# A change to a kernel

A Trainium2 kernel in raw Bass. Each change is traced through the code before it is run; then its result is given, and at the end why.

## The inputs

From the reference program:

~~~python
kernel_name = 'mk_adaln_ffn_d2_seqx_r4_87d449'
~~~

The reference program's inputs, by name, type and shape:

~~~text
x: float32 [64, 64, 1024]
cond_128: float32 [64, 128]
fside_S_0: float32 [64]
L0_cond_weight: float32 [64, 16, 9]
L0_cond_c_weight: float32 [64, 128]
L0_ffn_weight: float32 [1024, 1024]
L1_cond_W0: float32 [128, 128]
L1_cond_b0: float32 [128]
L1_cond_W1: float32 [128, 128]
L1_cond_b1: float32 [128]
L1_cond_W2: float32 [128, 8]
L1_cond_b2: float32 [8]
L1_cond_weight: float32 [8, 64, 64, 1]
L1_cond_bias_k: float32 [8, 64]
L1_ffn_W: float32 [1024, 1024]
L1_ffn_b: float32 [1024]
L1_ffn_A: float32 [1024, 32]
L1_ffn_Bmat: float32 [32, 1024]
L1_ffn_LiMEs: float32 [8, 32]
~~~

## The kernel

This version passes the check below. Parts that the changes do not touch are left out, as marked.

~~~python
from contextlib import ExitStack
import numpy as np
import concourse.bass as bass
from concourse import mybir
F32 = mybir.dt.float32
F16 = mybir.dt.float16
BF16 = mybir.dt.bfloat16
U32 = mybir.dt.uint32
I32 = mybir.dt.int32
ALU = mybir.AluOpType
ACT = mybir.ActivationFunctionType
AX = mybir.AxisListType
RMAX = bass.bass_isa.ReduceOp.absmax
P = 128
B, CH, L = 64, 64, 1024
GRP, CG = 4, 16
TAPS = 9
PH = 8
MB = L // PH
NT = B // 2
NL = L // P
HALF = L // 2
NK, HID = 8, 128
R, E = 32, 8
NTOK = B * CH
NANCH = NTOK // 2
NJ = NANCH // P
ZW = 64 + R + E
QMAX = 127.0
MAGIC = 12582912.0
EXPMASK = 0x7F800000
TOP = 13
def program(nc, x, cond, fside, w_conv, w_ctx, w_q, mlp_w0, mlp_b0, mlp_w1, mlp_b1, mlp_w2, mlp_b2,
            mix_w, mix_b, w_ffn, b_ffn, w_a, w_b, limes, out):
    ctx = ExitStack()
    with ctx:
        ctx.enter_context(nc.allow_non_contiguous_dma(reason="small weights"))
        def sb(name, shape, dt):
            return ctx.enter_context(nc.sbuf_tensor(name, shape, dt))
        sems = {}
        def sem(name):
            if name not in sems:
                sems[name] = ctx.enter_context(nc.semaphore(name))
            return sems[name]
# ... lines 45 to 49 left out
        x2_cols = stage[:, NTOK:NTOK + 2 * L].bitcast(F16).rearrange("p (s h c t) -> p s h c t", s=2, h=2, c=NL)
        xb = stage[:, NTOK + 2 * L:NTOK + 4 * L].rearrange("p (s l) -> p s l", s=2)
        wqT = sb("wqT", [P, PH, L], BF16)
        mixT = sb("mixT", [P, NT, P], F32)
        mixb_all = sb("mixb_all", [P, NT, P], F32)
        kw = mixb_all[0:NK, :, :].rearrange("k a t -> k (a t)").rearrange("k (o i) -> k o i", o=CH)
        x_in = sb("x_in", [P, 4, L], F32)
        x_blk = sb("x_blk", [P, 4, 2, PH, CG], F32)
        x_ph = sb("x_ph", [P, 2, GRP, MB + 1], F32)
        yb = sb("yb", [P, 8, MB], F32)
        yv = sb("yv", [P, 8, MB], F32)
        yq = sb("yq", [P, 8, MB], BF16)
        yqT = sb("yqT", [P, PH, P], BF16)
        f16 = sb("f16", [P, L], F16)
        x1 = sb("x1", [P, 2, L], F32)
        u = sb("u", [P, L], F32)
        wsc_b = sb("wsc_b", [P, L], F32)
        bias_b = sb("bias_b", [P, L], F32)
        ident = sb("ident", [P, P], F32)
# ... lines 69 to 97 left out
        z_w = sb("z_w", [P, NL, ZW], F16)
        scal = sb("scal", [P, 16], F32)
        rowmax = sb("rowmax", [P, 8], F32)
        chanmax = sb("chanmax", [8, CG], F32)
        chanmax_rep = sb("chanmax_rep", [8, PH, CG], F32)
        yscale = sb("yscale", [P, 8], F32)
        yinv = sb("yinv", [P, 8], F32)
        tok_junk = sb("tok_junk", [P, CG], F32)
        tok_scale = sb("tok_scale", [P, 4], F32)
        x1max = sb("x1max", [P, 1], F32)
        x1max_all = sb("x1max_all", [P, 1], F32)
        pool_turn = sb("pool_turn", [1, 2], F32)
        bound = sb("bound", [P, 2], F32)
        t_pair = sb("t_pair", [P, 4, 2], F32)
        t_all = sb("t_all", [P, NT, 2], F32)
        z_lo = sb("z_lo", [R + E, P], F32)
        limes_nat = sb("limes_nat", [E, R], F32)
        limesT = sb("limesT", [R, E], F32)
        b_rank = sb("b_rank", [R, L], F32)
# ... lines 117 to 127 left out
        ps = ctx.enter_context(nc.psum_tensor("ps", [P, 8 * 512], F32))
        def bank(n, k=1):
            return ps[:, n * 512:(n + k) * 512]
        ps_ph, ps_conv, ps_acc, ps_mix, ps_tr, ps_small = bank(0), bank(1, 2), bank(3, 2), bank(5), bank(6), bank(7)
        ps_trb = ps_tr.bitcast(BF16)
        x2_dram = nc.dram_tensor("x2_scratch", [NT, P, 2 * L], F16, kind="Internal").ap()
        xb_dram = nc.dram_tensor("xb_scratch", [NT, P, L], F32, kind="Internal").ap()
        def mix_bank(n, e):
            return bank(n)[e * CH:(e + 1) * CH, :].rearrange("p (o t) -> p o t", t=NT)
        def mix_block(n, e):
            return mixT[e * CH:(e + 1) * CH, :, e * CH + 16 * n:e * CH + 16 * n + 16].rearrange("p t o -> p o t")
        x_t = x.rearrange("(t b) c l -> t (b c) l", b=2)
        out_t = out.rearrange("(t b) c l -> t (b c) l", b=2)
        block = ctx.enter_context(nc.Block())
        def at(i, c, k=1, d=0):
            return i * (4 * k) + (k * c + d)
        def wait(eng, name, val):
            if not isinstance(val, int) or val > 0:
                eng.wait_ge(sem(name), val)
        def bodies(eng, body):
            for t in range(-1, 4):
                body(0, t, lambda o, t=t: 0 <= t + o < NT)
            n = NT // 4 - 2
            with eng.Fori(0, n) as i:
                for c in range(4, 8):
                    body(i, c, lambda o: True)
            for t in range(NT - 4, NT + 3):
                body(n, t - 4 * n, lambda o, t=t: 0 <= t + o < NT)
        @block.sync
        def _(sp):
            sp.dma_start(w_conv_nat[:, :, :], w_conv).then_inc(sem("conv_w_loaded"), 16)
            sp.dma_start(cond_nat[:, :], cond).then_inc(sem("cond_loaded"), 16)
            sp.dma_start(w_ctx_nat[:, :], w_ctx).then_inc(sem("cond_loaded"), 16)
            sp.dma_start(x_in[:, 0, :], x_t[0]).then_inc(sem("x_loaded0"), 16)
            for a in range(2):
                sp.dma_start(wq_nat.rearrange("p (a l) -> p a l", a=NL)[:, 4 * a:4 * a + 4, :],
                             w_q.rearrange("(a p) l -> p a l", p=P)[:, 4 * a:4 * a + 4, :]).then_inc(sem(f"wq_loaded{a}"), 16)
            for t in range(1, 4):
                sp.dma_start(x_in[:, t, :], x_t[t]).then_inc(sem(f"x_loaded{t}"), 16)
            sp.dma_start(w_nat, w_ffn.rearrange("(a p) l -> p a l", p=P)).then_inc(sem("w_loaded"), 16)
            sp.wait_ge(sem("conv_wT_ready"), 2)
            sp.wait_ge(sem("conv_w_zeroed"), 1)
            for p in range(PH):
                v = (p + 4) % PH
                sp.dma_start(conv_w[p * CG:(p + 1) * CG, :, v:v + TAPS, :], conv_wT[:, :, :, :]).then_inc(sem("conv_w_ready"), 16)
            def step(i, c, load=True, xb_out=True, x2_out=True):
                if load:
                    wait(sp, "x1_ready", at(i, c, 2, -6))
                    sp.dma_start(x_in[:, c % 4, :], x_t[at(i, c)]).then_inc(sem(f"x_loaded{c % 4}"), 16)
                if xb_out:
                    wait(sp, "xb_ready", at(i, c, 1, -3))
                    sp.dma_start(xb_dram[at(i, c, 1, -4)], xb[:, c % 2, :]).then_inc(sem(f"xb_saved{c % 2}"), 16)
                if x2_out:
                    wait(sp, "lo_ready", at(i, c, 2, -10))
                    sp.dma_start(x2_dram[at(i, c, 1, -6)],
                                 x2_cols[:, c % 2].rearrange("p h c t -> p (h c t)")).then_inc(sem(f"x2_saved{c % 2}"), 16)
            for c in range(4):
                step(1, c, x2_out=c >= 2)
            with sp.Fori(2, NT // 4) as i:
                for c in range(4):
                    step(i, c)
            for c in range(6):
                step(NT // 4, c, load=False, xb_out=c < 4)
            for s in range(2):
                sp.wait_ge(sem(f"x2_saved{s}"), 16 * (NT // 2))
                sp.wait_ge(sem(f"xb_saved{s}"), 16 * (NT // 2))
            def fetch(i, c):
                wait(sp, "h_ready", at(i, c, 1, -3))
                sp.dma_start(x2_in[:, c % 4].rearrange("p h c t -> p (h c t)"), x2_dram[at(i, c)]).then_inc(sem(f"x2_loaded{c % 4}"), 16)
                wait(sp, "out_ready", at(i, c, 2, -6))
                sp.dma_start(xb_in[:, c % 4, :], xb_dram[at(i, c)]).then_inc(sem(f"xb_loaded{c % 4}"), 16)
            for c in range(4):
                fetch(0, c)
            with sp.Fori(1, NT // 4) as i:
                for c in range(4):
                    fetch(i, c)
        @block.tensor
        def _(pe):
# ... lines 206 to 219 left out
            pe.wait_ge(sem("mlp_loaded"), 16 * 6)
            mm(ps_mix[:, 0:B], mw0[:, :], condT[:, :], start=True, stop=True).then_inc(sem("mlp_psum"), 1)
            pe.wait_ge(sem("h_act"), 1)
            mm(ps_mix[:, 64:64 + B], mw1[:, :], h0[:, :], start=True, stop=True).then_inc(sem("mlp_psum"), 1)
            pe.wait_ge(sem("h_act"), 2)
            mm(ps_mix[0:B, 128:128 + NK], h1[:, :], mw2[:, :], start=True, stop=True).then_inc(sem("mlp_psum"), 1)
            pe.wait_ge(sem("att_ready"), 1)
            tr(ps_mix[0:NK, 192:192 + B], att[:, :], ident[0:B, 0:B]).then_inc(sem("mlp_psum"), 1)
# ... lines 228 to 272 left out
            def phases(i, c, s):
                if s == 0:
                    wait(pe, "blk_ready", at(i, c, 1, 1))
                    wait(pe, "ph_ready", at(i, c, 4, 0))
                else:
                    wait(pe, "ph_ready", at(i, c, 4, 2))
                bk = ps_ph.rearrange("p (q m) -> p q m", q=4)
                for m in range(4):
                    last = tr(bk[:, :, m * 32:(m + 1) * 32], x_blk[:, m, s].rearrange("p e c -> p (e c)"), ident[:, :])
                last.then_inc(sem("ph_psum"), 1)
            def conv(i, c):
                wait(pe, "ph_ready", at(i, c, 4, 4))
                wait(pe, "yb_ready", at(i, c))
                for g in range(GRP):
                    o = ps_conv[:, g * 2 * MB:(g + 1) * 2 * MB]
                    w = conv_w[:, g].rearrange("p v c -> p (v c)")
                    xg = x_ph[:, g % 2, g // 2:GRP:2, :]
                    mm(o, w[:, P:2 * P], xg[:, :, 0:MB], start=True, stop=False)
                    last = mm(o, w[:, 0:P], xg[:, :, 1:MB + 1], start=False, stop=True)
                last.then_inc(sem("conv_ready"), 1)
            def max_rows(i, c):
                wait(pe, "rowmax_ready", at(i, c, 1, 1))
                wait(pe, "z_ready", at(i, c, 1, -2))
                tr(ps_small[0:8, 0:P], rowmax[:, :], ident[:, :]).then_inc(sem("rowmaxT_ready"), 1)
            def max_back(i, c):
                wait(pe, "chanmax_ready", at(i, c, 1, 1))
                mm(ps_small[:, 128:136], chanmax_rep[:, :, :].rearrange("p a c -> p (a c)"), ident[0:8, 0:8], start=True, stop=True)
                mm(ps_small[:, 144:144 + CG], set_rows[:, :], chanmax[:, :], start=True, stop=True).then_inc(sem("max_psum"), 1)
            def tokens_out(i, c):
                wait(pe, "yq_ready", at(i, c, 1, 1))
                for s in range(8):
                    last = tr(ps_trb[:, s * P:(s + 1) * P], yq[:, s, :], identb[:, :])
                last.then_inc(sem("yqT_psum"), 1)
            def int_product(i, c, h):
                wait(pe, "yqT_ready", at(i, c, 1, 1))
                wait(pe, "f_ready", at(i, c, 2, h - 1))
                for p in range(PH):
                    last = mm(ps_acc[:, h * HALF:(h + 1) * HALF], yqT[:, p, :], wqT[:, p, h * HALF:(h + 1) * HALF],
                              start=p == 0, stop=p == PH - 1)
                last.then_inc(sem("acc_ready"), 1)
            def mix(i, c, h):
                wait(pe, "x1_ready", at(i, c, 2, 1 + h))
                wait(pe, "u_ready", at(i, c, 2, h))
                for k in range(4):
                    ck = 4 * h + k
                    last = mm(ps_mix[:, k * P:(k + 1) * P], x1[:, c % 2, ck * P:(ck + 1) * P], mixT[:, at(i, c), :],
                              start=True, stop=True)
                last.then_inc(sem("mix_ready"), 1)
            def rank(i, c):
                wait(pe, "lo_ready", at(i, c, 2, 2))
                steps = at(i, c, 1, 3)
                wait(pe, "tok_scale_ready", min(steps, NT) if isinstance(steps, int) else steps)
                for k in range(NL):
                    mm(ps_small[0:ZW, 256:384], z_w[:, k, :], x2_cols[:, c % 2, 0, k, :], start=k == 0, stop=False, skip_group_check=True)
                for k in range(NL):
                    last = mm(ps_small[0:R + E, 256:384], z_w[:, k, 0:R + E], x2_cols[:, c % 2, 1, k, :],
                              start=False, stop=k == NL - 1, skip_group_check=True)
                last.then_inc(sem("z_psum"), 1)
            def body(i, c, on):
                if on(0):
                    conv(i, c)
                if on(-3):
                    rank(i, c - 3)
                if on(1):
                    phases(i, c + 1, 0)
                if on(0):
                    max_rows(i, c)
                if on(-2):
                    mix(i, c - 2, 0)
                if on(0):
                    max_back(i, c)
                if on(-1):
                    int_product(i, c - 1, 0)
                if on(-2):
                    mix(i, c - 2, 1)
                if on(1):
                    phases(i, c + 1, 1)
                if on(-1):
                    int_product(i, c - 1, 1)
                if on(0):
                    tokens_out(i, c)
            pe.wait_ge(sem("conv_w_ready"), 16 * PH)
            pe.wait_ge(sem("x_ph_zeroed"), 2)
            pe.wait_ge(sem("z_w_ready"), 1)
            bodies(pe, body)
            ps_h, ps_g = bank(0, 4), bank(4, 4)
            pe.wait_ge(sem("z_ready"), NT)
            anchors = zT.rearrange("p (j a e) -> p j a e", a=P, e=2)
            for j in range(NJ):
                mm(ps_g[:, j * E:(j + 1) * E], anchors[R:R + E, j, :, 1], ident[R:R + E, R:R + E], start=True, stop=True)
                last = mm(ps_g[:, 512 + j * E:512 + (j + 1) * E], anchors[0:R, j, :, 1], limesT[:, :], start=True, stop=True)
            last.then_inc(sem("logits_psum"), 1)
            def dense(i, c):
                wait(pe, f"x2_loaded{c % 4}", i * 16 + 16 * (c // 4 + 1))
                for h in range(2):
                    wait(pe, "out_ready", at(i, c, 2, h - 3))
                    o = ps_h[:, (c % 2) * L + h * HALF:(c % 2) * L + (h + 1) * HALF]
                    for k in range(NL):
                        for n, (a, w) in enumerate(((0, 0), (0, 1), (1, 0))):
                            mm(o, x2_in[:, c % 4, a, k, :], ffn_wT[:, w, k, h * HALF:(h + 1) * HALF],
                               start=k == 0 and n == 0, stop=False)
            def delta(i, c):
                wait(pe, "z_scaled_ready", at(i, c, 1, 1))
                for h in range(2):
                    o = ps_h[:, (c % 2) * L + h * HALF:(c % 2) * L + (h + 1) * HALF]
                    last = mm(o, z_scaled[:, c % 2, :], b_rank[:, h * HALF:(h + 1) * HALF], start=False, stop=True)
                last.then_inc(sem("h_ready"), 1)
# ... lines 380 to 387 left out
            for k in range(4):
                mm(ps_g[0:R, k * 512:(k + 1) * 512], limes_nat[:, :], gateT[:, k * 512:(k + 1) * 512],
                   start=True, stop=True).then_inc(sem("pmix_psum"), 1)
            delta(0, 0)
            delta(0, 1)
# ... lines 393 to 400 left out
        def _(act):
            A = nc.scalar.activation
# ... lines 403 to 416 left out
            A(conv_wT[:, :, 0:8, :].rearrange("p g k o -> p k g o"), ps_conv[0:CG, 0:512].rearrange("p (k g o) -> p k g o", k=8, g=GRP), ACT.Copy).then_inc(sem("conv_wT_ready"), 1)
            A(conv_wT[:, :, 8, :], ps_conv[0:CG, 512:576].rearrange("p (g o) -> p g o", g=GRP), ACT.Copy).then_inc(sem("conv_wT_ready"), 1)
            act.wait_ge(sem("condT_psum"), 1)
            A(condT[:, :], ps_small[:, 0:B], ACT.Copy).then_inc(sem("condT_ready"), 1)
            A(w_ctxT[:, :], ps_small[:, B:B + CH], ACT.Copy).then_inc(sem("w_ctxT_ready"), 1)
            act.wait_ge(sem("w_ctxT_ready"), 1)
            for g in range(GRP):
# ... lines 424 to 431 left out
            act.wait_ge(sem("mlp_psum"), 4)
            A(attT[:, :], ps_mix[0:NK, 192:192 + B], ACT.Copy).then_inc(sem("attT_ready"), 1)
            for o in range(NL + 1):
                if o < NL:
# ... lines 436 to 438 left out
                    A(yv[:, :, :].rearrange("p a b -> p (a b)"), wq_nat[:, o * L:(o + 1) * L], ACT.Identity,
                      scale=wq_inv[:, o:o + 1]).then_inc(sem("wq_scaled"), 1)
                if o >= 1:
                    act.wait_ge(sem("wqT_psum"), o)
                    bk = (ps_tr if (o - 1) % 2 == 0 else ps_ph).bitcast(BF16)
                    A(wqT[:, :, (o - 1) * P:o * P], bk.rearrange("p (e c) -> p e c", e=PH), ACT.Copy).then_inc(sem("wqT_ready"), 1)
            act.wait_ge(sem("wsc_psum"), 1)
            A(wsc_b[:, :], ps_acc, ACT.Copy).then_inc(sem("wsc_ready"), 1)
            for n in (1, 3):
                act.wait_ge(sem("mix_psum"), n + 1)
                for e in range(2):
                    A(mix_block(n, e), mix_bank(n, e), ACT.Copy).then_inc(sem("mixT_ready"), 1)
            act.wait_ge(sem("w_scale_ready"), 2)
            for c in range(NL):
                act.wait_ge(sem("wT_psum"), c + 1)
                bk = ps_conv if c % 2 == 0 else ps_acc
                A(ffn_wT[:, 0, c, :], bk, ACT.Copy, scale=scal[:, 2:3]).then_inc(sem("w_hi_ready"), 1)
            act.wait_ge(sem("limesT_psum"), 1)
            A(limesT[:, :], ps_small[0:R, 0:E], ACT.Copy).then_inc(sem("limesT_ready"), 1)
            def phase_rows(i, c, s):
                wait(act, "ph_psum", at(i, c, 2, s + 1))
                bk = ps_ph.rearrange("p (q m) -> p q m", q=4)
                A(x_ph[0:64, s, :, 0:MB], bk[0:64], ACT.Copy).then_inc(sem("ph_ready"), 1)
                A(x_ph[64:128, s, :, 1:MB + 1], bk[64:128], ACT.Copy).then_inc(sem("ph_ready"), 1)
            def scale_rows(i, c):
                wait(act, "yinv_ready", at(i, c, 1, 1))
                wait(act, "yq_ready", at(i, c))
                for s in range(8):
                    last = A(yv[:, s, :], yb[:, s, :], ACT.Copy, scale=yinv[:, s:s + 1])
                last.then_inc(sem("yv_ready"), 1)
            def tokens_sb(i, c):
                wait(act, "yqT_psum", at(i, c, 1, 1))
                A(yqT[:, :, :].rearrange("m p (s c) -> m s p c", s=8),
                  ps_trb.rearrange("m (s p c) -> m s p c", s=8, p=PH), ACT.Copy).then_inc(sem("yqT_ready"), 1)
            def high(i, c, h):
                wait(act, "u_ready", at(i, c, 2, 1 + h))
                if h == 0:
                    wait(act, "t_ready", at(i, c, 1, 1))
                    if not isinstance(i, int) or 4 * i + c >= 2:
                        wait(act, f"x2_saved{c % 2}", i * 32 + 16 * (c // 2))
                A(x2_cols[:, c % 2, 0, 4 * h:4 * h + 4, :].rearrange("p c t -> p (c t)"), u[:, h * HALF:(h + 1) * HALF],
                  ACT.Copy, scale=t_pair[:, c % 4, 0:1]).then_inc(sem("hi_ready"), 1)
            def rank_low(i, c):
                wait(act, "z_psum", at(i, c, 1, 1))
                A(z_lo[:, :], ps_small[64:ZW, 256:384], ACT.Copy, scale=t_pair[64:ZW, c % 4, 1:2]).then_inc(sem("z_lo_ready"), 1)
            def body(i, c, on):
                if on(-1):
                    tokens_sb(i, c - 1)
                if on(-3):
                    rank_low(i, c - 3)
                if on(1):
                    phase_rows(i, c + 1, 0)
                if on(-2):
                    high(i, c - 2, 0)
                if on(0):
                    scale_rows(i, c)
                if on(1):
                    phase_rows(i, c + 1, 1)
                if on(-2):
                    high(i, c - 2, 1)
            act.wait_ge(sem("x_ph_zeroed"), 2)
            act.wait_ge(sem("z_w_ready"), 1)
            bodies(act, body)
            act.wait_ge(sem("gate_in_ready"), 1)
            A(gate[:, 3], gate[:, 2], ACT.Exp).then_inc(sem("gate_exp_ready"), 1)
            act.wait_ge(sem("gate_in_ready"), 2)
            A(gate[:, 5], gate[:, 5], ACT.Exp, scale=-2.0).then_inc(sem("gate_exp_ready"), 1)
            act.wait_ge(sem("gateT_psum"), 1)
            for s in range(2):
                act.wait_ge(sem(f"x2_saved{s}"), 16 * (NT // 2))
            A(gateT[:, :], bank(4, 4)[0:E, :], ACT.Copy).then_inc(sem("gateT_ready"), 1)
            def store(i, c):
                wait(act, "out_ready", at(i, c, 2, 2))
                act.dma_start(out_t[at(i, c)], o_sb[:, c % 2, :]).then_inc(sem(f"out_saved{c % 2}"), 16)
# ... lines 513 to 515 left out
            for s in range(2):
                act.wait_ge(sem(f"out_saved{s}"), 16 * (NT // 2))
        @block.gpsimd
        def _(pool):
            g = nc.gpsimd
            g.memset(ident[:, :], 0.0).then_inc(sem("ident_zero"), 1)
            g.memset(identb[:, :], 0.0).then_inc(sem("ident_zero"), 1)
            g.memset(set_rows[:, :], 1.0).then_inc(sem("ident_zero"), 1)
            pool.wait_ge(sem("ident_zero"), 3)
            for m in (ident, identb):
                g.affine_select(out=m[:, :], in_=m[:, :], compare_op=ALU.not_equal, fill=1.0, base=0,
                                pattern=[[-1, P]], channel_multiplier=1).then_inc(sem("ident_ready"), 1)
            g.affine_select(out=set_rows[:, :], in_=set_rows[:, :], compare_op=ALU.is_ge, fill=0.0, base=0,
                            pattern=[[1, P]], channel_multiplier=-CG).then_inc(sem("set_rows_half"), 1)
            pool.wait_ge(sem("set_rows_half"), 1)
            g.affine_select(out=set_rows[:, :], in_=set_rows[:, :], compare_op=ALU.is_ge, fill=0.0, base=CG - 1,
                            pattern=[[-1, P]], channel_multiplier=CG).then_inc(sem("ident_ready"), 1)
            for e in range(2):
                g.memset(mixT[e * CH:(e + 1) * CH, :, (1 - e) * CH:(2 - e) * CH], 0.0).then_inc(sem("mixT_zeroed"), 1)
                pool.wait_ge(sem("mixT_zeroed"), e + 1)
            g.memset(conv_w[:, :, :, :], 0.0).then_inc(sem("conv_w_zeroed"), 1)
            pool.wait_ge(sem("conv_w_zeroed"), 1)
            g.memset(x_ph[0:64, :, :, MB:MB + 1], 0.0).then_inc(sem("x_ph_zeroed"), 1)
            pool.wait_ge(sem("x_ph_zeroed"), 1)
            g.memset(x_ph[64:128, :, :, 0:1], 0.0).then_inc(sem("x_ph_zeroed"), 1)
            pool.wait_ge(sem("x_ph_zeroed"), 2)
            pool.wait_ge(sem("w_max_ready"), 2)
            g.partition_all_reduce(scal[:, 8:10], scal[:, 0:2], P, RMAX).then_inc(sem("w_max_all"), 1)
            pool.wait_ge(sem("mix_max_ready"), 1)
            g.partition_all_reduce(scal[:, 10:11], scal[:, 6:7], P, RMAX).then_inc(sem("mix_max_all"), 1)
            def tile_max(i, c):
                wait(pool, "x1max_ready", at(i, c, 1, 1))
                wait(pool, "t_ready", at(i, c))
                g.tensor_tensor(pool_turn[:, 1:2], pool_turn[:, 0:1], pool_turn[:, 0:1], ALU.add)
                g.partition_all_reduce(x1max_all[:, :], x1max[:, :], P, RMAX).then_inc(sem("x1max_all_ready"), 1)
            def with_bias(i, c):
                wait(pool, "x1_ready", at(i, c, 2, 2))
                if not isinstance(i, int) or 4 * i + c >= 2:
                    wait(pool, f"xb_saved{c % 2}", i * 32 + 16 * (c // 2))
                g.tensor_tensor(xb[:, c % 2, :], x1[:, c % 2, :], bias_b[:, :], ALU.add).then_inc(sem("xb_ready"), 1)
            def add_layer0(i, c, h):
                wait(pool, "f_ready", at(i, c, 2, h + 1))
                if h == 0:
                    wait(pool, "mix_ready", at(i, c, 2, -2))
                    wait(pool, "x1max_ready", at(i, c, 1, -1))
                s = slice(h * HALF, (h + 1) * HALF)
                g.tensor_tensor(x1[:, c % 2, s], x_in[:, c % 4, s], f16[:, s], ALU.add).then_inc(sem("x1_ready"), 1)
            def body(i, c, on):
                if on(-2):
                    tile_max(i, c - 2)
                    with_bias(i, c - 2)
                if on(-1):
                    add_layer0(i, c - 1, 0)
                    add_layer0(i, c - 1, 1)
            g.memset(pool_turn[:, :], 0.0).then_inc(sem("pool_turn_ready"), 1)
            pool.wait_ge(sem("pool_turn_ready"), 1)
            pool.wait_ge(sem("bias_loaded"), 16)
            pool.wait_ge(sem("w_lo_ready"), NL)
            bodies(pool, body)
            pool.wait_ge(sem("gmax_ready"), 2)
            g.partition_all_reduce(gmx[:, 2:4], gmx[:, 0:2], P, RMAX).then_inc(sem("gmax_all"), 1)
        @block.vector
        def _(dve):
            v = nc.vector
            chain = [0]
            def link(ins):
                chain[0] += 1
                ins.then_inc(sem("vector_chain"), 1)
                dve.wait_ge(sem("vector_chain"), chain[0])
            dve.wait_ge(sem("ident_ready"), 3)
            v.tensor_reduce(chan_mask[:, :], ident[:, :].rearrange("p (s c) -> p c s", c=CG), AX.X, ALU.add).then_inc(sem("masks_ready"), 1)
            dve.wait_ge(sem("ctx_psum"), 1)
            dve.wait_ge(sem("fside_loaded"), 16 * PH)
            v.tensor_tensor(ybias[:, :, :].rearrange("p b g -> p g b"), ps_small[:, 128:128 + GRP * B].rearrange("p (g b) -> p g b", g=GRP),
                            fside_b[:, :].unsqueeze(2).to_broadcast([P, GRP, B]), ALU.add).then_inc(sem("ybias_ready"), 1)
            dve.wait_ge(sem("mlp_psum"), 3)
            v.tensor_tensor(att[:, :], ps_mix[0:B, 128:128 + NK], mb2_b[:, :], ALU.add).then_inc(sem("att_logits_ready"), 1)
            dve.wait_ge(sem("att_logits_ready"), 1)
            v.tensor_reduce(att_s[:, 0:1], att[:, :], AX.X, ALU.max, negate=True).then_inc(sem("att_logits_ready"), 1)
            dve.wait_ge(sem("att_exp_ready"), 1)
            link(v.tensor_reduce(att_s[:, 1:2], att_e[:, :], AX.X, ALU.add))
# ... lines 597 to 619 left out
            dve.wait_ge(sem("mixb_ready"), 8)
            v.tensor_reduce(scal[:, 6:7], mixT[:, :, :], AX.XY, ALU.max, apply_absolute_value=True).then_inc(sem("mix_max_ready"), 1)
            link(v.tensor_reduce(scal[:, 7:8], mixb_all[:, :, :], AX.XY, ALU.max, apply_absolute_value=True))
            dve.wait_ge(sem("w_loaded"), 16)
            v.tensor_reduce(scal[:, 0:1], stage[:, :], AX.X, ALU.max, apply_absolute_value=True).then_inc(sem("w_max_ready"), 1)
            dve.wait_ge(sem("a_loaded"), 16)
            v.tensor_reduce(scal[:, 1:2], a_nat[:, :, :], AX.XY, ALU.max, apply_absolute_value=True).then_inc(sem("w_max_ready"), 1)
            dve.wait_ge(sem("w_max_all"), 1)
            link(v.tensor_scalar(scal[:, 8:10], scal[:, 8:10], 1e-20, None, ALU.max))
# ... lines 629 to 648 left out
            link(v.tensor_scalar(scal[:, 11:12], scal[:, 10:11], float(CH), None, ALU.mult))
            link(v.tensor_scalar(scal[:, 12:13], scal[:, 7:8], 1e-20, None, ALU.add))
            def blocks(i, c):
                wait(dve, f"x_loaded{c % 4}", i * 16 + 16 * (c // 4 + 1))
                wait(dve, "ph_psum", at(i, c, 2, 0))
                for a in range(4):
                    last = v.transpose(x_blk[:, a].rearrange("p s e c -> p e s c"),
                                       x_in[:, c % 4, a * 256:(a + 1) * 256].rearrange("p (m e) -> p e m", e=PH))
                last.then_inc(sem("blk_ready"), 1)
            def tile_bound(i, c):
                wait(dve, "x1_ready", at(i, c, 2, 2))
                wait(dve, "x1max_all_ready", at(i, c))
                v.tensor_reduce(x1max[:, :], x1[:, c % 2, :], AX.X, ALU.max, apply_absolute_value=True).then_inc(sem("x1max_ready"), 1)
            def conv_bias(i, c):
                wait(dve, "conv_ready", at(i, c, 1, 1))
                wait(dve, "yv_ready", at(i, c))
                v.tensor_tensor(yb[:, :, :].rearrange("p (b g) m -> p b g m", b=2), ps_conv.rearrange("p (g b m) -> p b g m", g=GRP, b=2),
                                ybias[:, bass.ds(at(i, c, 2), 2), :].unsqueeze(3).to_broadcast([P, 2, GRP, MB]), ALU.add).then_inc(sem("yb_ready"), 1)
                wait(dve, "yb_ready", at(i, c, 1, 1))
                v.tensor_reduce(rowmax[:, :], yb[:, :, :], AX.X, ALU.max, apply_absolute_value=True).then_inc(sem("rowmax_ready"), 1)
            def tile_scale(i, c):
                wait(dve, "x1max_all_ready", at(i, c, 1, 1))
                v.tensor_scalar(bound[:, 0:1], x1max_all[:, :], scal[:, 11:12], scal[:, 12:13], ALU.mult, ALU.add).then_inc(sem("bound_ready"), 1)
                wait(dve, "bound_ready", at(i, c, 2, 1))
                v.tensor_scalar(bound[:, 1:2].bitcast(U32), bound[:, 0:1].bitcast(U32), EXPMASK, None, ALU.bitwise_and).then_inc(sem("bound_ready"), 1)
                wait(dve, "bound_ready", at(i, c, 2, 2))
                v.tensor_scalar(t_pair[:, c % 4, 0:1].bitcast(I32), bound[:, 1:2].bitcast(I32), -1.0, float((254 + TOP) << 23), ALU.mult, ALU.add).then_inc(sem("t_half"), 1)
                v.tensor_scalar(t_pair[:, c % 4, 1:2].bitcast(I32), bound[:, 1:2].bitcast(I32), float(-(TOP << 23)), None, ALU.add).then_inc(sem("t_half"), 1)
                wait(dve, "t_half", at(i, c, 2, 2))
                v.tensor_copy(t_all[:, at(i, c), :], t_pair[:, c % 4, :]).then_inc(sem("t_ready"), 1)
            def rank_out(i, c):
                wait(dve, "z_lo_ready", at(i, c, 1, 1))
                v.scalar_tensor_tensor(zT[0:R + E, bass.ds(at(i, c, P), P)], ps_small[0:R + E, 256:384], t_pair[0:R + E, c % 4, 1:2],
                                       z_lo[:, :], ALU.mult, ALU.add).then_inc(sem("z_ready"), 1)
            def chan_max(i, c):
                wait(dve, "rowmaxT_ready", at(i, c, 1, 1))
                v.tensor_reduce(chanmax[:, :], ps_small[0:8, 0:P].rearrange("p (a c) -> p c a", a=PH), AX.X, ALU.max).then_inc(sem("chanmax_half"), 1)
                wait(dve, "chanmax_half", at(i, c, 1, 1))
                v.tensor_copy(chanmax_rep[:, :, :], chanmax[:, :].unsqueeze(1).to_broadcast([8, PH, CG])).then_inc(sem("chanmax_ready"), 1)
            def scales(i, c):
                wait(dve, "max_psum", at(i, c, 1, 1))
                v.tensor_scalar(yscale[:, :], ps_small[:, 128:136], 1.0 / QMAX, 1e-30, ALU.mult, ALU.max).then_inc(sem("yscale_ready"), 1)
                v.tensor_tensor_reduce(tok_junk[:, :], ps_small[:, 144:144 + CG], chan_mask[:, :], scale=1.0 / QMAX, scalar=0.0,
                                       op0=ALU.mult, op1=ALU.add, accum_out=tok_scale[:, c % 4:c % 4 + 1]).then_inc(sem("tok_scale_ready"), 1)
                wait(dve, "yscale_ready", at(i, c, 1, 1))
                wait(dve, "yv_ready", at(i, c))
                v.reciprocal(yinv[:, :], yscale[:, :]).then_inc(sem("yinv_ready"), 1)
            def mixed(i, c, h):
                wait(dve, "mix_ready", at(i, c, 2, h + 1))
                wait(dve, "hi_ready", at(i, c, 2, h - 1))
                v.tensor_tensor(u[:, h * HALF:(h + 1) * HALF].rearrange("p (k t) -> p k t", k=4),
                                ps_mix.rearrange("p (k t) -> p k t", k=4),
                                mixb_all[:, bass.ds(at(i, c), 1), :].to_broadcast([P, 4, P]), ALU.add).then_inc(sem("u_ready"), 1)
            def low(i, c, h):
                wait(dve, "hi_ready", at(i, c, 2, h + 1))
                v.scalar_tensor_tensor(x2_cols[:, c % 2, 1, 4 * h:4 * h + 4, :].rearrange("p k t -> p (k t)"), u[:, h * HALF:(h + 1) * HALF],
                                       t_pair[:, c % 4, 0:1], x2_cols[:, c % 2, 0, 4 * h:4 * h + 4, :].rearrange("p k t -> p (k t)"),
                                       ALU.mult, ALU.subtract).then_inc(sem("lo_ready"), 1)
            def layer0(i, c, h):
                wait(dve, "acc_ready", at(i, c, 2, h + 1))
                wait(dve, "tok_scale_ready", at(i, c, 1, 1))
                wait(dve, "x1_ready", at(i, c, 2, h - 1))
                s = slice(h * HALF, (h + 1) * HALF)
                v.scalar_tensor_tensor(f16[:, s], ps_acc[:, s], tok_scale[:, c % 4:c % 4 + 1], wsc_b[:, s], ALU.mult, ALU.mult).then_inc(sem("f_ready"), 1)
            def rounded(i, c):
                wait(dve, "yv_ready", at(i, c, 1, 1))
                wait(dve, "yqT_psum", at(i, c))
                v.tensor_scalar(yq[:, :, :].rearrange("p s m -> p (s m)"), yv[:, :, :].rearrange("p s m -> p (s m)"), MAGIC, -MAGIC,
                                ALU.add, ALU.add).then_inc(sem("yq_ready"), 1)
            def body(i, c, on):
                if on(1):
                    blocks(i, c + 1)
                if on(-2):
                    tile_bound(i, c - 2)
                if on(0):
                    conv_bias(i, c)
                if on(-2):
                    tile_scale(i, c - 2)
                if on(-3):
                    rank_out(i, c - 3)
                if on(0):
                    chan_max(i, c)
                if on(-2):
                    mixed(i, c - 2, 0)
                if on(0):
                    scales(i, c)
                if on(-2):
                    low(i, c - 2, 0)
                if on(-1):
                    layer0(i, c - 1, 0)
                if on(0):
                    rounded(i, c)
                if on(-2):
                    mixed(i, c - 2, 1)
                if on(-1):
                    layer0(i, c - 1, 1)
                if on(-2):
                    low(i, c - 2, 1)
            bodies(dve, body)
            ps_g = bank(4, 4)
            dve.wait_ge(sem("logits_psum"), 1)
            h_log, d_log, lg, ex, pr, mk, wt, gt = (gate[:, n] for n in range(8))
            flat = lambda a: a.rearrange("p j e -> p (j e)")
            link(v.tensor_scalar(flat(h_log), ps_g[:, 0:NJ * E], scal[:, 4:5], None, ALU.mult))
            link(v.tensor_tensor(h_log, h_log, bias_b[:, 0:E].unsqueeze(1).to_broadcast([P, NJ, E]), ALU.add))
            v.tensor_scalar(flat(d_log), ps_g[:, 512:512 + NJ * E], scal[:, 5:6], None, ALU.mult).then_inc(sem("logits_read"), 1)
            v.tensor_reduce(gmx[:, 0:1], h_log, AX.XY, ALU.max, apply_absolute_value=True).then_inc(sem("gmax_ready"), 1)
            dve.wait_ge(sem("logits_read"), 1)
            v.tensor_reduce(gmx[:, 1:2], d_log, AX.XY, ALU.max, apply_absolute_value=True).then_inc(sem("gmax_ready"), 1)
            dve.wait_ge(sem("gmax_all"), 1)
            link(v.tensor_scalar(gmx[:, 4:6], gmx[:, 2:4], 1e-6, None, ALU.max))
# ... lines 760 to 786 left out
            def rank_cols(i, c):
                wait(dve, "h_ready", at(i, c, 1, -1))
                v.tensor_scalar(z_scaled[:, c % 2, :], zT[0:R, bass.ds(at(i, c, P), P)], t_all[0:R, at(i, c), 0:1], None,
                                ALU.mult).then_inc(sem("z_scaled_ready"), 1)
            def finish(i, c):
                wait(dve, "h_ready", at(i, c, 1, 1))
                wait(dve, f"xb_loaded{c % 4}", i * 16 + 16 * (c // 4 + 1))
                if not isinstance(i, int) or 4 * i + c >= 2:
                    wait(dve, f"out_saved{c % 2}", i * 32 + 16 * (c // 2))
                for h in range(2):
                    s = slice(h * HALF, (h + 1) * HALF)
                    v.scalar_tensor_tensor(o_sb[:, c % 2, s], bank(2 * (c % 2) + h), unscale[:, bass.ds(at(i, c), 1)], xb_in[:, c % 4, s],
                                           ALU.mult, ALU.add).then_inc(sem("out_ready"), 1)
# ... lines 800 to 815 left out
_INS = ['x', 'cond_128', 'fside_S_0', 'L0_cond_weight', 'L0_cond_c_weight', 'L0_ffn_weight', 'L1_cond_W0', 'L1_cond_b0',
        'L1_cond_W1', 'L1_cond_b1', 'L1_cond_W2', 'L1_cond_b2', 'L1_cond_weight', 'L1_cond_bias_k', 'L1_ffn_W', 'L1_ffn_b',
        'L1_ffn_A', 'L1_ffn_Bmat', 'L1_ffn_LiMEs']
def kernel(**inputs):
# ... lines 820 to 825 left out
    for name in _INS:
        a = _np.ascontiguousarray(inputs[name])
        arrays[f"in_{name}"] = a
        args.append(nc.dram_tensor(f"in_{name}", a.shape, _mybir.dt.from_np(a.dtype), kind="ExternalInput").ap())
    args.append(nc.dram_tensor("out", (B, CH, L), F32, kind="ExternalOutput").ap())
# ... lines 831 to 834 left out
~~~

## The check

Each version is built for the chip and then run in the instruction-level simulator with its race detector on. The run must end, and the outputs must be finite and agree with the reference within bounds. A version can fail by a data race, a semaphore race, a deadlock, NaN or inf, wrong values, a read of memory that it has not written, or a refusal by the build. The simulator fills memory that was never written with NaN and refuses most reads of bytes that still belong to an earlier tile. The race detector takes semaphore waits and drains, with what follows from them, as order. Queue order serves between TensorE's matmuls and transposes, except in the row-tile case below; on another engine it does not order a compute instruction's write after an earlier compute instruction's read, whatever the distance. It also counts as data races, when nothing orders them, two engines on one PSUM bank and 32-partition quadrant, reads included; two matmuls from different row tiles of one tiling mode into one bank and quadrant; and two Pool instructions in which different Q7 cores both read or both write the same 16 partitions, the cores being counted from each operand's start partition. A wait on an engine's compute instruction covers its earlier compute instructions. Most reads of SBUF or PSUM bytes last written under another tensor's name are refused, padding included.

## Change 1, to the kernel above

~~~diff
--- before.py
+++ after.py
@@ -56,7 +56,7 @@
         x_in = sb("x_in", [P, 4, L], F32)
         x_blk = sb("x_blk", [P, 4, 2, PH, CG], F32)
         x_ph = sb("x_ph", [P, 2, GRP, MB + 1], F32)
-        yb = sb("yb", [P, 8, MB], F32)
+        yb = sb("yb", [P, 2, 8, MB], F32)
         yv = sb("yv", [P, 8, MB], F32)
         yq = sb("yq", [P, 8, MB], BF16)
         yqT = sb("yqT", [P, PH, P], BF16)
@@ -104,6 +104,7 @@
         yinv = sb("yinv", [P, 8], F32)
         tok_junk = sb("tok_junk", [P, CG], F32)
         tok_scale = sb("tok_scale", [P, 4], F32)
+        abs_junk = sb("abs_junk", [P, L], BF16)
         x1max = sb("x1max", [P, 1], F32)
         x1max_all = sb("x1max_all", [P, 1], F32)
         pool_turn = sb("pool_turn", [1, 2], F32)
@@ -145,13 +146,14 @@
             if not isinstance(val, int) or val > 0:
                 eng.wait_ge(sem(name), val)
         def bodies(eng, body):
-            for t in range(-1, 4):
+            first = 5
+            n = (NT - 1 - first) // 4
+            for t in range(-1, first):
                 body(0, t, lambda o, t=t: 0 <= t + o < NT)
-            n = NT // 4 - 2
             with eng.Fori(0, n) as i:
-                for c in range(4, 8):
+                for c in range(first, first + 4):
                     body(i, c, lambda o: True)
-            for t in range(NT - 4, NT + 3):
+            for t in range(first + 4 * n, NT + 4):
                 body(n, t - 4 * n, lambda o, t=t: 0 <= t + o < NT)
         @block.sync
         def _(sp):
@@ -174,19 +176,19 @@
                 if load:
                     wait(sp, "x1_ready", at(i, c, 2, -6))
                     sp.dma_start(x_in[:, c % 4, :], x_t[at(i, c)]).then_inc(sem(f"x_loaded{c % 4}"), 16)
+                if x2_out:
+                    wait(sp, "lo_ready", at(i, c, 2, -8))
+                    sp.dma_start(x2_dram[at(i, c, 1, -5)],
+                                 x2_cols[:, (c + 1) % 2].rearrange("p h c t -> p (h c t)")).then_inc(sem(f"x2_saved{(c + 1) % 2}"), 16)
                 if xb_out:
                     wait(sp, "xb_ready", at(i, c, 1, -3))
                     sp.dma_start(xb_dram[at(i, c, 1, -4)], xb[:, c % 2, :]).then_inc(sem(f"xb_saved{c % 2}"), 16)
-                if x2_out:
-                    wait(sp, "lo_ready", at(i, c, 2, -10))
-                    sp.dma_start(x2_dram[at(i, c, 1, -6)],
-                                 x2_cols[:, c % 2].rearrange("p h c t -> p (h c t)")).then_inc(sem(f"x2_saved{c % 2}"), 16)
             for c in range(4):
-                step(1, c, x2_out=c >= 2)
+                step(1, c, x2_out=c >= 1)
             with sp.Fori(2, NT // 4) as i:
                 for c in range(4):
                     step(i, c)
-            for c in range(6):
+            for c in range(5):
                 step(NT // 4, c, load=False, xb_out=c < 4)
             for s in range(2):
                 sp.wait_ge(sem(f"x2_saved{s}"), 16 * (NT // 2))
@@ -292,7 +294,7 @@
                 last.then_inc(sem("conv_ready"), 1)
             def max_rows(i, c):
                 wait(pe, "rowmax_ready", at(i, c, 1, 1))
-                wait(pe, "z_ready", at(i, c, 1, -2))
+                wait(pe, "z_ready", at(i, c, 1, -3))
                 tr(ps_small[0:8, 0:P], rowmax[:, :], ident[:, :]).then_inc(sem("rowmaxT_ready"), 1)
             def max_back(i, c):
                 wait(pe, "chanmax_ready", at(i, c, 1, 1))
@@ -320,7 +322,7 @@
                 last.then_inc(sem("mix_ready"), 1)
             def rank(i, c):
                 wait(pe, "lo_ready", at(i, c, 2, 2))
-                steps = at(i, c, 1, 3)
+                steps = at(i, c, 1, 4)
                 wait(pe, "tok_scale_ready", min(steps, NT) if isinstance(steps, int) else steps)
                 for k in range(NL):
                     mm(ps_small[0:ZW, 256:384], z_w[:, k, :], x2_cols[:, c % 2, 0, k, :], start=k == 0, stop=False, skip_group_check=True)
@@ -329,28 +331,28 @@
                               start=False, stop=k == NL - 1, skip_group_check=True)
                 last.then_inc(sem("z_psum"), 1)
             def body(i, c, on):
+                if on(-3):
+                    mix(i, c - 3, 0)
+                if on(-1):
+                    max_rows(i, c - 1)
                 if on(0):
                     conv(i, c)
+                if on(-1):
+                    max_back(i, c - 1)
                 if on(-3):
-                    rank(i, c - 3)
+                    mix(i, c - 3, 1)
+                if on(-2):
+                    int_product(i, c - 2, 0)
+                if on(-4):
+                    rank(i, c - 4)
                 if on(1):
                     phases(i, c + 1, 0)
-                if on(0):
-                    max_rows(i, c)
                 if on(-2):
-                    mix(i, c - 2, 0)
-                if on(0):
-                    max_back(i, c)
-                if on(-1):
-                    int_product(i, c - 1, 0)
-                if on(-2):
-                    mix(i, c - 2, 1)
+                    int_product(i, c - 2, 1)
                 if on(1):
                     phases(i, c + 1, 1)
                 if on(-1):
-                    int_product(i, c - 1, 1)
-                if on(0):
-                    tokens_out(i, c)
+                    tokens_out(i, c - 1)
             pe.wait_ge(sem("conv_w_ready"), 16 * PH)
             pe.wait_ge(sem("x_ph_zeroed"), 2)
             pe.wait_ge(sem("z_w_ready"), 1)
@@ -464,7 +466,7 @@
                 wait(act, "yinv_ready", at(i, c, 1, 1))
                 wait(act, "yq_ready", at(i, c))
                 for s in range(8):
-                    last = A(yv[:, s, :], yb[:, s, :], ACT.Copy, scale=yinv[:, s:s + 1])
+                    last = A(yv[:, s, :], yb[:, c % 2, s, :], ACT.Copy, scale=yinv[:, s:s + 1])
                 last.then_inc(sem("yv_ready"), 1)
             def tokens_sb(i, c):
                 wait(act, "yqT_psum", at(i, c, 1, 1))
@@ -476,26 +478,33 @@
                     wait(act, "t_ready", at(i, c, 1, 1))
                     if not isinstance(i, int) or 4 * i + c >= 2:
                         wait(act, f"x2_saved{c % 2}", i * 32 + 16 * (c // 2))
+                    wait(act, "z_psum", at(i, c, 1, -1))
                 A(x2_cols[:, c % 2, 0, 4 * h:4 * h + 4, :].rearrange("p c t -> p (c t)"), u[:, h * HALF:(h + 1) * HALF],
                   ACT.Copy, scale=t_pair[:, c % 4, 0:1]).then_inc(sem("hi_ready"), 1)
             def rank_low(i, c):
                 wait(act, "z_psum", at(i, c, 1, 1))
+                wait(act, "z_ready", at(i, c))
                 A(z_lo[:, :], ps_small[64:ZW, 256:384], ACT.Copy, scale=t_pair[64:ZW, c % 4, 1:2]).then_inc(sem("z_lo_ready"), 1)
+            def row_sums(i, c):
+                wait(act, "x1_ready", at(i, c, 2, 2))
+                wait(act, "x1max_all_ready", at(i, c))
+                A(abs_junk[:, :], x1[:, c % 2, :], ACT.Abs, accum_out=x1max[:, :]).then_inc(sem("x1max_ready"), 1)
             def body(i, c, on):
+                if on(-3):
+                    row_sums(i, c - 3)
+                if on(-2):
+                    tokens_sb(i, c - 2)
+                if on(-3):
+                    high(i, c - 3, 0)
                 if on(-1):
-                    tokens_sb(i, c - 1)
+                    scale_rows(i, c - 1)
                 if on(-3):
-                    rank_low(i, c - 3)
+                    high(i, c - 3, 1)
+                if on(-4):
+                    rank_low(i, c - 4)
                 if on(1):
                     phase_rows(i, c + 1, 0)
-                if on(-2):
-                    high(i, c - 2, 0)
-                if on(0):
-                    scale_rows(i, c)
-                if on(1):
                     phase_rows(i, c + 1, 1)
-                if on(-2):
-                    high(i, c - 2, 1)
             act.wait_ge(sem("x_ph_zeroed"), 2)
             act.wait_ge(sem("z_w_ready"), 1)
             bodies(act, body)
@@ -561,12 +570,12 @@
                 s = slice(h * HALF, (h + 1) * HALF)
                 g.tensor_tensor(x1[:, c % 2, s], x_in[:, c % 4, s], f16[:, s], ALU.add).then_inc(sem("x1_ready"), 1)
             def body(i, c, on):
+                if on(-3):
+                    tile_max(i, c - 3)
+                    with_bias(i, c - 3)
                 if on(-2):
-                    tile_max(i, c - 2)
-                    with_bias(i, c - 2)
-                if on(-1):
-                    add_layer0(i, c - 1, 0)
-                    add_layer0(i, c - 1, 1)
+                    add_layer0(i, c - 2, 0)
+                    add_layer0(i, c - 2, 1)
             g.memset(pool_turn[:, :], 0.0).then_inc(sem("pool_turn_ready"), 1)
             pool.wait_ge(sem("pool_turn_ready"), 1)
             pool.wait_ge(sem("bias_loaded"), 16)
@@ -655,17 +664,14 @@
                     last = v.transpose(x_blk[:, a].rearrange("p s e c -> p e s c"),
                                        x_in[:, c % 4, a * 256:(a + 1) * 256].rearrange("p (m e) -> p e m", e=PH))
                 last.then_inc(sem("blk_ready"), 1)
-            def tile_bound(i, c):
-                wait(dve, "x1_ready", at(i, c, 2, 2))
-                wait(dve, "x1max_all_ready", at(i, c))
-                v.tensor_reduce(x1max[:, :], x1[:, c % 2, :], AX.X, ALU.max, apply_absolute_value=True).then_inc(sem("x1max_ready"), 1)
             def conv_bias(i, c):
                 wait(dve, "conv_ready", at(i, c, 1, 1))
-                wait(dve, "yv_ready", at(i, c))
-                v.tensor_tensor(yb[:, :, :].rearrange("p (b g) m -> p b g m", b=2), ps_conv.rearrange("p (g b m) -> p b g m", g=GRP, b=2),
+                wait(dve, "yv_ready", at(i, c, 1, -1))
+                v.tensor_tensor(yb[:, c % 2].rearrange("p (b g) m -> p b g m", b=2), ps_conv.rearrange("p (g b m) -> p b g m", g=GRP, b=2),
                                 ybias[:, bass.ds(at(i, c, 2), 2), :].unsqueeze(3).to_broadcast([P, 2, GRP, MB]), ALU.add).then_inc(sem("yb_ready"), 1)
+            def row_max(i, c):
                 wait(dve, "yb_ready", at(i, c, 1, 1))
-                v.tensor_reduce(rowmax[:, :], yb[:, :, :], AX.X, ALU.max, apply_absolute_value=True).then_inc(sem("rowmax_ready"), 1)
+                v.tensor_reduce(rowmax[:, :], yb[:, c % 2], AX.X, ALU.max, apply_absolute_value=True).then_inc(sem("rowmax_ready"), 1)
             def tile_scale(i, c):
                 wait(dve, "x1max_all_ready", at(i, c, 1, 1))
                 v.tensor_scalar(bound[:, 0:1], x1max_all[:, :], scal[:, 11:12], scal[:, 12:13], ALU.mult, ALU.add).then_inc(sem("bound_ready"), 1)
@@ -716,34 +722,32 @@
                 v.tensor_scalar(yq[:, :, :].rearrange("p s m -> p (s m)"), yv[:, :, :].rearrange("p s m -> p (s m)"), MAGIC, -MAGIC,
                                 ALU.add, ALU.add).then_inc(sem("yq_ready"), 1)
             def body(i, c, on):
+                if on(-1):
+                    chan_max(i, c - 1)
+                if on(-3):
+                    tile_scale(i, c - 3)
+                    mixed(i, c - 3, 0)
+                    low(i, c - 3, 0)
+                if on(-1):
+                    scales(i, c - 1)
+                if on(0):
+                    conv_bias(i, c)
+                if on(-3):
+                    mixed(i, c - 3, 1)
                 if on(1):
                     blocks(i, c + 1)
                 if on(-2):
-                    tile_bound(i, c - 2)
+                    layer0(i, c - 2, 0)
+                if on(-1):
+                    rounded(i, c - 1)
+                if on(-3):
+                    low(i, c - 3, 1)
+                if on(-4):
+                    rank_out(i, c - 4)
                 if on(0):
-                    conv_bias(i, c)
+                    row_max(i, c)
                 if on(-2):
-                    tile_scale(i, c - 2)
-                if on(-3):
-                    rank_out(i, c - 3)
-                if on(0):
-                    chan_max(i, c)
-                if on(-2):
-                    mixed(i, c - 2, 0)
-                if on(0):
-                    scales(i, c)
-                if on(-2):
-                    low(i, c - 2, 0)
-                if on(-1):
-                    layer0(i, c - 1, 0)
-                if on(0):
-                    rounded(i, c)
-                if on(-2):
-                    mixed(i, c - 2, 1)
-                if on(-1):
-                    layer0(i, c - 1, 1)
-                if on(-2):
-                    low(i, c - 2, 1)
+                    layer0(i, c - 2, 1)
             bodies(dve, body)
             ps_g = bank(4, 4)
             dve.wait_ge(sem("logits_psum"), 1)
~~~

### Trace

1. The hunks in order.
- `yb` gains a leading slot dimension of 2 (+4 KiB per partition, MB=128); `abs_junk` adds 2 KiB.
- `bodies`: first=5, n=(32-1-5)//4=6; prologue t=-1..4, loop, epilogue t=29..35.
- sync `step`: x2 store moves ahead of xb, offset -6 becomes -5, slot (c+1)%2, threshold -8.
- PE: `z_ready` threshold in `max_rows`, `steps` in `rank`, body order and lags.
- ACT: `yb` slot, `z_psum` wait in `high`, `z_ready` wait in `rank_low`, new `row_sums` writing `x1max` through an accumulator, body order.
- Pool: lags one deeper.
- DVE: `tile_bound` removed, `row_max` split out, body order.

2. Loop coverage. NT=32. The loop takes i=0..5, c=5..8, so t=5..28; the epilogue starts at 5+24=29 with i=6, c=t-24=5..11, up to t=35. Lag 4 covers 31 at t=35. In the loop c-4 ranges 1..4 and c+1 reaches 9, i=5 giving tile 29. All `on` are true for t=5..28 (t-4>=1, t+1<=29). Parity and c%4 agree with t because 4i is a multiple of 4. Closed.

3. Register guards. `high(i, c-3)` in the loop has c=2..5, with `x2_saved` threshold i*32+16*(c//2): tile 2 waits 16 on slot 0, tile 4 (c=4) waits 32; tile 6 (i=1,c=2) waits 48, which is three earlier stores 0,2,4. Correct. In the prologue t=4 runs tile 1, guard 1>=2 false. Epilogue tile 26 has i=6, c=2: 192+16=208=13 stores. Right. `with_bias` uses the same form at lag 3. `blocks(c+1)` with c+1=6: `x_loaded2`, i*16+32; tile 6 is the second load of slot 2. Right.

4. Sync. For tile T=at(i,c), x2 stores T-5 from slot (T-5)%2=(c+1)%2, needing `lo_ready` 2(T-5)+2=2T-8. Correct. step(1,1) stores tile 0; the last step(8,4) has T=36, tile 31. Semaphore names stay per slot, 16 stores each. `at(i,c,1,-5)` at i=1,c=1 is 0. The load waits `x1_ready` 2T-6, i.e. tile T-4 finished; xb T-4 waits `xb_ready` T-3. Does the x2 wait block a load that produces it? Load T precedes x2 of T-5, and `low` of T-5 occurs at DVE t=T-2, in which `blocks(T-1)` is issued; only loads through T-1 are needed. No cycle there.

5. Order on the engines within trip t. DVE: chan_max(t-1), tile_scale(t-3), mixed0, low0(t-3), scales(t-1), conv_bias(t), mixed1(t-3), blocks(t+1), layer0_0(t-2), rounded(t-1), low1(t-3), rank_out(t-4), row_max(t), layer0_1(t-2). PE: mix0(t-3), max_rows(t-1), conv(t), max_back(t-1), mix1(t-3), int0(t-2), rank(t-4), phases0(t+1), int1(t-2), phases1, tokens_out(t-1). ACT: row_sums(t-3), tokens_sb(t-2), high0(t-3), scale_rows(t-1), high1, rank_low(t-4), phase_rows. Pool: tile_max(t-3), with_bias, add(t-2).

6. Deadlock walk, middle trip. mix0(t-3) needs `x1_ready` 2(t-3)+1 (Pool at t-1) and `u_ready` 2(t-3), from the prior trip. max_rows needs rowmax(t-1), prior trip, and `z_ready` t-3, meaning rank_out(t-4)... threshold at(i,c-1,1,-3)=t-4, so tiles 0..t-5: prior trip's rank_out(t-5). Good. conv(t) needs `ph_ready` 4t+4 (prior trip) and `yb_ready` t. max_back needs chan_max. mix1 waits `u_ready` 2(t-3)+1, from mixed0. That needs tile_scale for DVE to reach it, whose `x1max_all_ready` comes from Pool tile_max, whose `x1max_ready` comes from ACT row_sums(t-3), first in ACT's trip; its `x1_ready` came from Pool at t-1. high0 needs `t_ready` and `z_psum` t-4 (rank(t-5)+1 count: at(i,c-3,1,-1)=t-4, ranks 0..t-5, prior trip). int0(t-2) needs `yqT_ready` t-1 from tokens_sb(t-2), and tokens_out(t-2) was prior. low0 needs high0; scales needs max_back; scale_rows needs scales; conv_bias needs conv. mixed1 needs mix1 and `hi_ready` 2(t-3), i.e. earlier tiles' both halves: closed by prior trip. layer0_0 needs int0; rounded needs scale_rows and `yqT_psum` t-1. low1 needs high1, which needs mixed1. rank_out needs rank_low, after high1, needing rank(t-4): `lo_ready` 2(t-4)+2, prior trip's low1; `tok_scale_ready` (t-4)+4=t, i.e. scales(t-1), this trip, issued before. phases0 needs blocks(t+1) and phase_rows of the prior tile. int1 needs `f_ready` 2(t-2), prior. layer0_1 needs int1, which sits after phases0, needing only blocks. phases1 needs `ph_ready` from phase_rows0, after rank_low. No cycle. For t=-1 only phases run; x_loaded0 serves blocks.

7. Ends: at t=35 rank(31) has steps min(35,32)=32. In the loop rank(28-4=24) has 28. Prologue t=4 gives rank(0), 4 scales: tiles 0..3 by scales(t-1=3). Good.

8. PSUM bank 7 quadrants: max_rows' write, chan_max read, max_back, scales reads, rank, rank_low, rank_out share it. rank(t-4) after scales through `tok_scale_ready` t, a semaphore on the last PSUM reader `tensor_tensor_reduce`, which covers the earlier `yscale` read. rank_low waits `z_psum`; rank_out waits `z_lo_ready`, so ACT and DVE are ordered. max_rows(t-1) must follow rank_out(t-5): `z_ready` t-4 gives exactly that. max_back after chan_max by `chanmax_ready`. Bank 6: tokens_out(t-1) writes after tokens_sb(t-2): PE int0(t-2) waited `yqT_ready` t-1. Bank 5: mix0(t-3) waits `u_ready` 2(t-3), all prior mixed reads. Banks 3,4: int0(t-2) waits `f_ready` 2(t-2)-1, layer0 half 0 of the previous tile; int1 waits the rest. Separate halves are separate banks. Banks 1,2: conv waits `yb_ready` t. Bank 0 is unchanged in its waits.

9. SBUF hazards. `yb` slot t%2 is overwritten by conv_bias(t) after scale_rows(t-2), by `yv_ready` t-1. It also overwrites row_max(t-2)'s read on DVE itself: conv(t) follows max_rows(t-1) on PE, which waited `rowmax_ready` t, and `conv_ready` carries it. `rowmax` is rewritten by row_max(t) after max_rows(t-1)'s read: scales waits `max_psum`, after it on PE, and DVE waited. `yinv` by scales(t-1) waits `yv_ready` t-1. `yv` waits `yq_ready` t-1. `yqT` by tokens_sb(t-2) against int1(t-3): `yqT_psum` t-1 comes from tokens_out(t-2), after int1(t-3) on PE. `yq` waits `yqT_psum`. `tok_scale` slot (t-1)%4 was read by layer0(t-5), DVE's own read: `acc`/`f_ready` waited since by PE int1(t-4), carried by `max_psum`. `chanmax` rewrite: prior max_back precedes `rowmaxT_ready`.

10. `x1max`: the ACT write for t-3 must follow Pool's read for t-4: `x1max_all_ready` t-3 does. `x1max_all` is written by Pool after `t_ready` t-3. `abs_junk` is rewritten by ACT each trip: a same-engine write after write; `x1max_all_ready` for the previous tile follows Pool's wait on `x1max_ready` of it, so the earlier row_sums had finished. `pool_turn` keeps its two neighbours.

11. `x1` slot (t-2)%2 is rewritten by add_layer0(t-2), after reads of t-4 by row_sums, mix and with_bias. It waits `mix_ready` 2(t-2)-2, mixes of tiles 0..t-4, and `x1max_ready` t-3. with_bias(t-4) is Pool's own read: is it ordered before the write? with_bias(t-3) waits `xb_saved` for t-5 only. But tile_max(t-3) waits `t_ready` t-3, not with_bias. Test of the carry: `f_ready` for tile t-2 comes from layer0, which waited `x1_ready` 2(t-2)-1, the increment of add(t-3,0), issued on Pool after with_bias(t-4). A wait on a compute instruction covers the engine's earlier compute instructions, so this closes.

12. `u`: mixed0(t-3) overwrites what low0(t-4) read on DVE. mix0(t-3) waited `u_ready` 2(t-3), from mixed1(t-4), which follows low0(t-4) in the new order; `mix_ready` returns it. mixed1 against low1(t-4): mix1 waited mixed0(t-3), issued after it. `x2_cols`: high0(t-3) waits `x2_saved` (hence low of t-5) and `z_psum` t-4, which is rank(t-5). `z_lo` is guarded by `z_ready` t-4. `f16` waits `x1_ready` as shown. `x_ph` for t+1 follows conv(t) through `ph_psum`. `tok_junk`: rounded's `yv_ready` follows `yinv_ready`, issued after the previous reduce. `t_pair` slot reuse is four tiles back, past `z_ready`.

13. Values. `accum_out` with `ACT.Abs` yields the row sum, not the row maximum, of |x1|. Is the scale still safe? The sum is at least the maximum, so `bound` stays an upper bound of |u| and fp16 cannot overflow. It is at most 1024 times larger; a typical excess of some 2^8 lowers u*t, yet the low half keeps an absolute step near 2^-24, so about 20 bits survive for typical u. The unscale uses the same `t_pair`, so the power of two cancels.

14. Legality. The Trainium skill (ScalarE: Activation LUTs) states that an ACTIVATE can give an accumulator output and that abs sits in every table set; its companion page on activation tables says fp32 results are added along the free dimension, so the BF16 `abs_junk` does not narrow the sum. `x1max` is [P,1] fp32 in SBUF, fully written before Pool reads it.

15. Tail. PE waits `z_ready` 32, which follows rank_low(31), hence all ACT bank reads; DVE's earlier reads precede it. Sync waits the last `x2_saved`, after low1(31). Growth is 6 KiB and several tensors are left out, so the space total cannot be formed; aliases in the left-out lines cannot be judged.

16. Weighing: no failing interleaving was found. The riskiest new access is the ACT overwrite of `x1max`, closed by `wait(act, "x1max_all_ready", at(i, c))`; next is `yb`'s two slots, closed by `wait(dve, "yv_ready", at(i, c, 1, -1))`. The residual risks are unseen space and the looser bound's precision. The forecast is a pass.

Verdict before the run: it passes the check (chance of passing: 83 in 100).

### Result

The version failed with a data race.

~~~text
PsumBankConflict: PSUM bank conflict (core 0): PE WRITE(ps) and the earlier DVE READ(ps) both use PSUM bank 7, partitions 0-31, and nothing orders them: the earlier instruction is DVE instruction #875 and engine PE is only synchronized with DVE instructions through #874.
Prior Instruction I-4105 : DVE TensorScalarPtr wait:S[z_lo_ready]>=31 out=[dt.float32@stage_set+3840:[[8192, 40], [1, 128]]] in=[dt.float32@ps_set+3840:[[4096, 40], [1, 128]], dt.float32@t_pair_set+5:[[8, 40], [1, 1]], dt.float32@z_lo_set:[[128, 40], [1, 128]]] op0=AluOpType.mult reverse0=False op1=AluOpType.add reverse1=False apply_transpose=False is_tensor_scalar_addr=False is_scalar_tensor_tensor=True is_tensor_tensor_scan=False negate_second_output=False  update:S[z_ready]++1
Current Instruction I-1801 :  PE Matmult wait:S[tok_scale_ready]>=32 out=[dt.float32@ps_set+3840:[[4096, 104], [1, 128]]] in=[dt.float16@stage_set+10240:[[16384, 128], [1, 128]], dt.float16@z_w_set:[[832, 128], [1, 104]]] start_tensor_calc=True stop_tensor_calc=False tile_size=(128, 128) tile_position=(0, 0) 
~~~

## Trying a fix

The message pairs `rank_out(30)` (the DVE read, `z_lo_ready` >= 31) with `rank(31)`'s first PE write to bank 7 (`tok_scale_ready` >= 32, slot 1 of `x2_cols`). In trip t, `rank(t-4)` must follow `rank_out(t-5)`. `max_rows` carries this through t=32, and `mix(t-3, 1)` through t=34, because its `u_ready` comes from `mixed` after that read. At t=35 neither runs. The change placed `low(i, c - 3, 1)` before `rank_out(i, c - 4)`, so `lo_ready` 64 comes from just ahead of `rank_out(30)`; previously it came after the preceding rank's read. A repair needs `z_ready` >= T before `rank(T)` writes. Putting it in `rank` covers every trip without altering the new DVE order. The other printed bank reuses have their own waits or carried orders through the tail.

~~~diff
--- before.py
+++ after.py
@@ -323,4 +323,5 @@
             def rank(i, c):
                 wait(pe, "lo_ready", at(i, c, 2, 2))
+                wait(pe, "z_ready", at(i, c))
                 steps = at(i, c, 1, 4)
                 wait(pe, "tok_scale_ready", min(steps, NT) if isinstance(steps, int) else steps)
~~~

For tile 31 the new wait asks for 31 `z_ready` increments, the last from `rank_out(30)` itself, so its bank read is ordered before the write. `rank_out(t-5)` belongs to the preceding trip and depends only on the preceding rank, so no cycle forms. The wait adds no memory. What remains is a later hazard that the stopped run hid, in the left-out tail, and the accuracy under the larger row-sum bound. A pass is likely. Chance of passing: 85 in 100.

The patched version passed the check.

The pass confirms that the one added wait cures the fault; the patched version was not run on a chip. Through trip 34 it repeats an order already carried, so it gives up no printed overlap, and at t=35 it supplies the missing one. The whole change stays. Putting `rank_out` ahead of `low(i, c - 3, 1)` is another place, but was not run. The forecast's "depends only on the preceding rank" is too narrow: `rank_out` also waits for `rank_low` through `z_lo_ready`.

## Why change 1 failed

The rule comes from the check: two engines on one PSUM bank and quadrant need an order, reads included. Before the change, `rank_out` preceded `low` in the DVE trip, so `lo_ready` covered it. The added `z_ready` wait also orders ACT's read in `rank_low(30)`, which the message does not name. A run on the chip could be harmed: the Trainium skill's PSUM page states that such an overlap raises a hardware error. Not run.

The trace in hindsight. Step 8 fell short by omission. It said "rank(t-4) after scales through `tok_scale_ready` t" and that for `max_rows` "`z_ready` t-4 gives exactly that". Both are true of the calls they name, but `max_rows` stops after trip 32, and step 8 never asked for the order of `rank(t-4)` after `rank_out(t-5)` by itself. Step 7 had even written "at t=35 rank(31) has steps min(35,32)=32", but took it as a count and did not ask what order was left.

Listing the calls still on in trips 33 to 35 would have shown that the last `rank` has no `mix` before it in its own trip. Reading the DVE body for trip 34, `low(31, 1)` then `rank_out(30)`, would have shown its remaining wait falling one instruction short. For PSUM, step 15 checked what follows `z_ready` 32, not the drain trips before it. Step 16 then named unseen space and precision as the residual risks and left out the drain.

To carry over. When a change reorders a software-pipelined body, recheck each reuse of a PSUM bank or an SBUF buffer in the last drain trips, with the guarded-off calls removed and clamped waits at their real values, since a wait that carried the order may no longer run.
